# A change to a kernel

A Trainium2 kernel in Tile for eight cores. Each change is traced through the code before it is run; then its result is given, and at the end why.

## The inputs

From the reference program:

~~~python
kernel_name = 'mk_seq_postln_d2_jaxref_r8_b4c302'
~~~

The reference program's inputs, by name, type and shape, before any split over the cores:

~~~text
L0_attn_x: bfloat16 [2, 512, 512]
L0_attn_Wqkv: bfloat16 [512, 384]
L0_attn_bqkv: bfloat16 [384]
L0_attn_Wo: bfloat16 [128, 512]
L0_attn_bo: bfloat16 [512]
L0_ffn_ln_w: bfloat16 [512]
L0_ffn_gate_w: bfloat16 [1792, 512]
L0_ffn_up_w: bfloat16 [1792, 512]
L0_ffn_down_w: bfloat16 [512, 1792]
L1_attn_w_qkv: bfloat16 [768, 512]
L1_attn_b_qkv: bfloat16 [768]
L1_attn_w_o: bfloat16 [512, 512]
L1_attn_b_o: bfloat16 [512]
L1_ffn_gate_w: bfloat16 [513, 3]
L1_ffn_gate_b: bfloat16 [3]
L1_ffn_w1: bfloat16 [3, 512, 512]
L1_ffn_b1: bfloat16 [3, 512]
L1_ffn_w2: bfloat16 [3, 512, 512]
L1_ffn_b2: bfloat16 [3, 512]
~~~

## The kernel

This version passes the check below. Lines that stand in the diff are not repeated here, as marked.

~~~python
import numpy as np
import concourse.bass as bass
from concourse import mybir
from concourse.masks import make_identity
BF = mybir.dt.bfloat16
F32 = mybir.dt.float32
A = mybir.AluOpType
ACT = mybir.ActivationFunctionType
AX = mybir.AxisListType.X
EPS = 1e-5
GROUPS = [list(range(8))]
C_COS, C_SIN, C_TXT, C_VIS, C_BM, C_B0, C_W = 0, 16, 32, 33, 34, 42, 50
def input_shard_spec():
    return {"L0_attn_x": ("core_a", None, None)}
def core_table():
    t = np.zeros((8, 128, C_W), dtype=np.float32)
    inv = 1.0 / 10000.0 ** (np.arange(0, 16, 2, dtype=np.float32) / 16.0)
    nv = int(512 * 0.3)
    for c in range(8):
        pos = (c % 4) * 128 + np.arange(128, dtype=np.float32)
        ang = (pos[:, None] * inv[None, :]).astype(np.float32)
        t[c, :, C_COS:C_COS + 16] = np.repeat(np.cos(ang), 2, axis=1)
        s = np.sin(ang)
        t[c, :, C_SIN:C_SIN + 16] = np.stack([-s, s], axis=-1).reshape(128, 16)
        t[c, :, C_TXT] = (pos >= nv) / (float(512 - nv) * 512.0)
        t[c, :, C_VIS] = (pos < nv) / (float(nv) * 512.0)
        for r in range(8):
# ... lines 28 to 33 stand in the diff
    PE, DVE, SC, GP = nc.tensor, nc.vector, nc.scalar, nc.gpsimd
    table = nc.inline_tensor(core_table().reshape(8 * 128, C_W), name="core_table")
    ET = mybir.EngineType
    with tc.tile_pool(name="sb", bufs=1) as sb, \
            tc.tile_pool(name="wk", bufs=2) as wk, \
# ... lines 39 to 53 stand in the diff
            for _ in range(n):
                PE.matmul(dst, junk[:, 0:128], junk[:, 0:cols] if rhs is None else rhs, start=True, stop=True)
        x = ins["L0_attn_x"]
        xT = sb.tile([128, 4, 512], BF, name="xT")
        xoT = sb.tile([128, 4, 128], BF, name="xoT")
        wqk0 = sb.tile([128, 4, 256], BF, name="wqk0")
        wv0 = sb.tile([128, 4, 128], BF, name="wv0")
        wo0 = sb.tile([128, 512], BF, name="wo0")
        cst = sb.tile([128, C_W], F32, name="cst")
        rows = sb.tile([1, 1792], BF, name="rows")
        R_BO0, R_BQKV1, R_BO1 = 0, 512, 1280
        rows2 = sb.tile([1, 1536], BF, name="rows2")
        b1c = sb.tile([4, 3, 128], BF, name="b1c")
        colsrc = sb.tile([4, 128], BF, name="colsrc")
        lnsrc = sb.tile([4, 128], BF, name="lnsrc")
        dmy = sb.tile([128, 1], F32, name="dmy")
        nhalf = sb.tile([128, 2], F32, name="nhalf")
        DVE.memset(nhalf[:], -0.5)
        gw = sb.tile([128, 4, 3], BF, name="gw")
        grow = sb.tile([1, 8], BF, name="grow")
        wq_ = ins["L0_attn_Wqkv"].rearrange("(k p) f -> p k f", p=128)
        nc.sync.dma_start_transpose(out=xT[:], in_=x[0])
        nc.scalar.dma_start(out=wqk0[:], in_=wq_[:, :, 0:256])
        GP.dma_start(out=colsrc[0:3, :], in_=ins["L0_attn_bqkv"].rearrange("(a p) -> a p", p=128))
        GP.dma_start(out=lnsrc[:], in_=ins["L0_ffn_ln_w"].rearrange("(a p) -> a p", p=128))
        nc.scalar.dma_start(out=wv0[:], in_=wq_[:, :, 256:384])
        nc.scalar.dma_start(out=wo0[:], in_=ins["L0_attn_Wo"][:, :])
        SC.activation(dmy[:], nhalf[:, 0:1], ACT.Exp)
        GP.dma_start(out=rows[:, R_BO0:R_BO0 + 512], in_=ins["L0_attn_bo"].rearrange("(a f) -> a f", a=1))
        GP.dma_start(out=rows[:, R_BQKV1:R_BQKV1 + 768], in_=ins["L1_attn_b_qkv"].rearrange("(a f) -> a f", a=1))
        GP.dma_start(out=rows[:, R_BO1:R_BO1 + 512], in_=ins["L1_attn_b_o"].rearrange("(a f) -> a f", a=1))
        GP.dma_start(out=cst[:], in_=table[bass.ds(nc.gpsimd.partition_id() * 128, 128), :])
        GP.dma_start(out=b1c[:], in_=ins["L1_ffn_b1"].rearrange("e (t f) -> t e f", f=128))
        GP.dma_start(out=rows2[:, :], in_=ins["L1_ffn_b2"].rearrange("e f -> (e f)").rearrange("(a f) -> a f", a=1))
        GP.dma_start(out=gw[:], in_=ins["L1_ffn_gate_w"][0:512, :].rearrange("(k p) e -> p k e", p=128))
        GP.dma_start(out=grow[:, 0:3], in_=ins["L1_ffn_gate_w"][512:513, :])
        GP.dma_start(out=grow[:, 3:6], in_=ins["L1_ffn_gate_b"].rearrange("(a f) -> a f", a=1))
        NG = [(0, 896), (896, 896)]
        ND = [(0, 1024), (1024, 512), (1536, 256)]
        gT, uT, dT = [], [], []
        for g, (o, n) in enumerate(NG):
            t = sb.tile([128, 4, n], BF, name=f"gT{g}")
            nc.sync.dma_start_transpose(out=t[:], in_=ins["L0_ffn_gate_w"][o:o + n, :])
            gT.append(t)
            t = sb.tile([128, 4, n], BF, name=f"uT{g}")
            nc.sync.dma_start_transpose(out=t[:], in_=ins["L0_ffn_up_w"][o:o + n, :])
            uT.append(t)
        for g, (o, n) in enumerate(ND):
            t = sb.tile([128, n // 128, 512], BF, name=f"dT{g}")
            nc.sync.dma_start_transpose(out=t[:], in_=ins["L0_ffn_down_w"][:, o:o + n])
            dT.append(t)
        wqkv1 = sb.tile([128, 4, 768], BF, name="wqkv1")
        nc.sync.dma_start_transpose(out=wqkv1[:], in_=ins["L1_attn_w_qkv"][:, :])
        wo1 = sb.tile([128, 4, 512], BF, name="wo1")
        nc.sync.dma_start_transpose(out=wo1[:], in_=ins["L1_attn_w_o"][:, :])
        ones1 = sb.tile([1, 128], BF, name="ones1")
        DVE.memset(ones1[:], 1.0)
        onesf = sb.tile([128, 128], F32, name="onesf")
        DVE.memset(onesf[:], 1.0)
        row0f = sb.tile([128, 128], F32, name="row0f")
        DVE.memset(row0f[:], 0.0)
        DVE.memset(row0f[0:1, :], 1.0)
        maskq = sb.tile([128, 128], BF, name="maskq")
        DVE.memset(maskq[:], 0.0)
        GP.affine_select(out=maskq[:], in_=maskq[:], pattern=[[-1, 128]], compare_op=A.is_ge,
                         fill=-1e30, base=0, channel_multiplier=1)
        BW = 98
        snd = sb.tile([128, 8, BW], BF, name="snd")
        rcv = sb.tile([128, 8, BW], BF, name="rcv")
        qm = sb.tile([128, 8, 4, 32], BF, name="qm")
        GP.memset(qm[:], 0.0)
        zk = sb.tile([128, 8, 224], BF, name="zk")
        GP.memset(zk[:], 0.0)
        GP.memset(snd[:, :, 80:81], 1.0)
        GP.memset(snd[:, :, 97:98], 1.0)
        ecst = sb.tile([128, 4], F32, name="ecst")
        GP.memset(ecst[:], float(np.e))
        Lp = sb.tile([128, 8], F32, name="Lp")
        GP.memset(Lp[:], -1e30)
        gs = sb.tile([128, 8], F32, name="gs")
        GP.memset(gs[:], 0.0)
        ind = sb.tile([4, 4, 128], BF, name="ind")
        GP.tensor_copy(ind[:], idn[0:4, 0:4].unsqueeze(2).to_broadcast([4, 4, 128]))
        def layernorm_stats(ys, n, k):
            st = wk.tile([128, 2, 6], F32, name=f"st{k}", tag="st")
            for h in range(2):
                DVE.bn_stats(st[:, h, :], ys[h])
            mv = wk.tile([128, 2], F32, name=f"mv{k}", tag="mv")
            DVE.bn_aggr(mv[:], st[:].rearrange("p a b -> p (a b)"))
            ve = wk.tile([128, 2], F32, name=f"ve{k}", tag="ve")
            DVE.tensor_scalar(ve[:, 0:1], mv[:, 1:2], 1.0, EPS, A.mult, A.add)
# ... lines 145 to 155 stand in the diff
            for h in range(2):
                tp = mm2((128, 2, 128), BF, name=f"tp{k}{h}")
                for c in range(2):
                    PE.transpose(tp[:, c, :], src[:, (2 * h + c) * 128:(2 * h + c + 1) * 128], idn[:])
                if scale is None:
                    (SC.copy if h else DVE.tensor_copy)(dst[:, 2 * h:2 * h + 2, :], tp[:])
                    continue
                for c in range(2 * h, 2 * h + 2):
                    if h == 0:
# ... lines 165 to 273 stand in the diff
            for t in range(n // 128):
                for h in range(2):
# ... lines 276 to 286 stand in the diff
        x2 = sb.tile([128, 512], BF, name="x2")
# ... lines 288 to 299 stand in the diff
            s4 = src.rearrange("p (h i t) -> p h i t", i=8, t=2)
            cosb = cst[:, C_COS:C_COS + 16].unsqueeze(1).to_broadcast([128, nh, 16])
            sinb = cst[:, C_SIN:C_SIN + 16].rearrange("p (i t) -> p i t", t=2)
            ta = sb.tile([128, nh, 16], F32, name=f"ra{k}")
            tb = sb.tile([128, nh, 8, 2], F32, name=f"rb{k}")
            DVE.tensor_tensor(ta[:], s3, cosb, A.mult)
            for t in range(2):
                DVE.tensor_tensor(tb[:, :, :, t], s4[:, :, :, 1 - t],
                                  sinb[:, :, t].unsqueeze(1).to_broadcast([128, nh, 8]), A.mult)
            return ta, tb
        ka, kb = rope(kvp[:, 0:128], 8, "k")
        GP.tensor_tensor(snd[:, :, 64:80], ka[:], kb[:].rearrange("p h i t -> p h (i t)"), A.add)
        for hf, eng in ((0, GP), (1, DVE)):
            qa, qb = rope(qp[:, 256 * hf:256 * hf + 256], 16, f"q{hf}")
            eng.tensor_tensor(snd[:, 4 * hf:4 * hf + 4, 0:64].rearrange("p s (j d) -> p s j d", d=16),
                              qa[:].rearrange("p (s j) d -> p s j d", j=4),
                              qb[:].rearrange("p (s j) i t -> p s j (i t)", j=4), A.add)
        (recv,) = cc.sems
        inc = cc.remote_dma_broadcast_einops(rcv[:], snd[:], remote_sem=recv, rearrange="R p S f -> S p R f")
        cc.wait_inc(recv, inc, acquire=[rcv[:]])
        cc1.__exit__(None, None, None)
        DVE.tensor_copy(zk[:, 0:4, 96:113], rcv[:, 0:4, 64:81])
        DVE.tensor_copy(qm[:, 0:4, :, 0:16], rcv[:, 0:4, 0:64].rearrange("p r (j d) -> p r j d", d=16))
        GP.tensor_copy(zk[:, 4:8, 96:113], rcv[:, 4:8, 64:81])
        GP.tensor_copy(qm[:, 4:8, :, 0:16], rcv[:, 4:8, 0:64].rearrange("p r (j d) -> p r j d", d=16))
        w1, w2 = [], []
        for w, nm, lst in ((ins["L1_ffn_w1"], "w1", w1), (ins["L1_ffn_w2"], "w2", w2)):
            for e in range(3):
                t = sb.tile([128, 4, 512], BF, name=f"{nm}_{e}")
                GP.tensor_copy(t[0:1, 0, 0:1], rcv[0:1, 7, 0:1])
                nc.sync.dma_start(out=t[:], in_=w[e].rearrange("(k p) f -> p k f", p=128))
                lst.append(t)
        snd2 = sb.tile([128, 8, 64], BF, name="snd2")
        rcv2 = sb.tile([128, 8, 64], BF, name="rcv2")
# ... lines 334 to 352 stand in the diff
                return 2 if units[u][1] >= 2 else 1
            def s_mm(u, p):
                if p >= parts(u):
                    return
                b, i = units[u]
                n = (i + 1) * 128
                S = big(name="S")
                nh = 4 // parts(u)
                w = min(n, 512) if i >= 2 else 512 // (4 if i == 0 else 2)
                heads = S[:].rearrange("p a k -> p (a k)")[:, 0:nh * (512 if i >= 2 else w)].rearrange(
                    "p (j k) -> p j k", j=nh)[:, :, 0:n]
                Sg[u, p] = heads
                lhs = QT[b][:, i * 128:(i + 1) * 128]
                if i >= 2:
                    for jj in range(nh):
                        PE.matmul(heads[:, jj, :], lhs, KB[b][:, nh * p + jj, 0:n], start=True, stop=False)
                        PE.matmul(heads[:, jj, i * 128:n], idn[:], maskq[:], start=False, stop=True)
                    return
                per = 4 if i == 0 else 2
                for j0 in range(0, nh, per):
                    PE.matmul(heads[:, j0:j0 + per, i * 128:n], idn[:],
                              maskq[:].unsqueeze(1).to_broadcast([128, per, 128]), start=True, stop=False)
                    for jj in range(j0, j0 + per):
                        for kk in range(i + 1):
                            c = slice(kk * 128, (kk + 1) * 128)
                            PE.matmul(heads[:, jj, c], lhs, KB[b][:, nh * p + jj, c],
                                      start=False, stop=jj == j0 + per - 1 and kk == i)
            def s_max(u, p):
                if p >= parts(u):
                    return
                b, i = units[u]
                nh = 4 // parts(u)
# ... lines 385 to 419 stand in the diff
                                  rcv[:, 4 * b + kk, 81:98], start=kk == 0, stop=kk == i)
            def norm(b):
                o3 = ovt[b][:, 0:272].rearrange("p (a d) -> p a d", d=17)
                ri = wk.tile([128, 16], F32, name="ri", tag="ri")
# ... lines 424 to 460 stand in the diff
        with tc.collective(replica_groups=GROUPS, shared_outs=[rcv2[:]], sems=1) as cc:
            (recv,) = cc.sems
# ... lines 463 to 469 stand in the diff
        hpa, hpb = big(name="hpa"), big(name="hpb")
# ... lines 471 to 482 stand in the diff
        x3T = sb.tile([128, 4, 128], BF, name="x3T")
        transpose4(x3, x3T, "x3")
        absum = sb.tile([128, 1], F32, name="absum")
        DVE.tensor_reduce(absum[:], x3[:], axis=AX, op=A.add, apply_absolute_value=True)
        hTs = [sb.tile([128, 512], BF, name=f"hT{e}") for e in range(3)]
        ORDER = (0, 2, 1)
        def gemm1(e, cs):
            for c in cs:
                for t in range(4):
# ... lines 492 to 498 stand in the diff
        DVE.tensor_tensor(lg[:, 0:3], lgp[:, 0:3], gcon[:, 3:6], A.add)
        DVE.tensor_scalar(lg[:, 3:5], cst[:, C_TXT:C_TXT + 2], absum[:], None, A.mult)
        gemm1(0, (2, 3))
        SC.activation(hTs[0][:], hps[0], ACT.Tanh)
        gx = acc1((128, 8), F32, name="gx")
        PE.matmul(gx[:, 0:2], onesf[:], lg[:, 3:5], start=True, stop=True)
        PE.matmul(gx[:, 2:5], row0f[:], lg[:, 0:3], start=True, stop=True)
        DVE.tensor_copy(gs[:, 0:5], gx[:, 0:5])
        gr = sb.tile([128, 8, 8], F32, name="gr")
        with tc.collective(replica_groups=GROUPS, shared_outs=[gr[:]], sems=1) as cc:
            (recv,) = cc.sems
            inc = cc.remote_dma_broadcast_einops(gr[:], gs[:], remote_sem=recv, repeat="R p f -> S p R f")
            cc.wait_inc(recv, inc, acquire=[gr[:]])
        gemm1(2, range(4))
        th = sb.tile([128, 512], F32, name="th")
        SC.activation(th[:], hps[2], ACT.Tanh, scale=0.5)
        DVE.scalar_tensor_tensor(hTs[2][:], th[:], 1.0, hps[2], A.add, A.mult)
        gemm1(1, range(4))
        SC.activation(hTs[1][:], hps[1], ACT.Gelu)
        eps = {0: mm2(name="ep0"), 2: mm2(name="ep2")}
        for e in (0, 2):
# ... lines 520 to 526 stand in the diff
                PE.matmul(e1[h], hTs[1][:, t * 128:(t + 1) * 128], w2[1][:, t, H[h]], start=False, stop=t == 3)
        gsel = sb.tile([128, 5, 8], F32, name="gsel")
        gt = sb.tile([128, 8], F32, name="gt")
        DVE.tensor_tensor(gsel[:, 0:2, :], gr[:, :, 0:2].rearrange("p r f -> p f r"),
                          cst[:, C_BM:C_BM + 8].unsqueeze(1).to_broadcast([128, 2, 8]), A.mult)
        DVE.tensor_tensor(gsel[:, 2:5, :], gr[:, :, 2:5].rearrange("p r f -> p f r"),
                          cst[:, C_B0:C_B0 + 8].unsqueeze(1).to_broadcast([128, 3, 8]), A.mult)
        DVE.tensor_reduce(gt[:, 0:5], gsel[:], axis=AX, op=A.add)
        ratio = sb.tile([128, 2], F32, name="ratio")
        DVE.tensor_scalar(ratio[:, 0:1], gt[:, 1:2], 1e-8, None, A.add)
        DVE.reciprocal(ratio[:, 1:2], ratio[:, 0:1])
        DVE.tensor_tensor(ratio[:, 0:1], ratio[:, 1:2], gt[:, 0:1], A.mult)
        L1 = sb.tile([128, 3], F32, name="L1")
        DVE.scalar_tensor_tensor(Lp[:, 0:3], gcon[:, 0:3], ratio[:, 0:1], lg[:, 0:3], A.mult, A.add)
        DVE.scalar_tensor_tensor(L1[:], gcon[:, 0:3], ratio[:, 0:1], gt[:, 2:5], A.mult, A.add)
        so = sb.tile([128, 8], F32, name="so")
        DVE.max(so[:], Lp[:])
        df = sb.tile([128, 4], F32, name="df")
        DVE.tensor_scalar(df[:, 0:3], so[:, 0:3], so[:, 0:1], None, A.subtract)
        ge = sb.tile([128, 4], F32, name="ge")
        GP.tensor_tensor(ge[:, 0:3], ecst[:, 0:3], df[:, 0:3], A.pow)
        bt = sb.tile([128, 4], F32, name="bt")
        DVE.tensor_tensor(bt[:, 0:2], L1[:, 0:1].to_broadcast([128, 2]), L1[:, 1:3], A.is_ge)
        DVE.tensor_tensor(bt[:, 2:3], L1[:, 1:2], L1[:, 2:3], A.is_ge)
        wins = sb.tile([128, 4], F32, name="wins")
        DVE.tensor_tensor(wins[:, 0:1], bt[:, 0:1], bt[:, 1:2], A.add)
        DVE.scalar_tensor_tensor(wins[:, 1:2], bt[:, 2:3], 1.0, bt[:, 0:1], A.add, A.subtract)
        DVE.scalar_tensor_tensor(wins[:, 2:3], bt[:, 1:2], -1.0, bt[:, 2:3], A.mult, A.subtract)
        DVE.tensor_scalar(wins[:, 2:3], wins[:, 2:3], 2.0, None, A.add)
        sel = sb.tile([128, 2, 3], F32, name="sel")
        DVE.tensor_scalar(sel[:, 0, :], wins[:, 0:3], 2.0, None, A.is_equal)
        DVE.tensor_scalar(sel[:, 1, :], wins[:, 0:3], 1.0, None, A.is_equal)
        DVE.tensor_scalar(sel[:, :, 2], sel[:, :, 2], 0.5, None, A.mult)
        gm = sb.tile([128, 4], F32, name="gm")
        DVE.tensor_reduce(gm[:, 0:1], ge[:, 0:3], axis=AX, op=A.add)
        DVE.scalar_tensor_tensor(gm[:, 1:2], ge[:, 0:1], 1.0, ge[:, 1:2], A.mult, A.add)
        DVE.scalar_tensor_tensor(gm[:, 2:3], gm[:, 0:1], 1e-8, gm[:, 1:2], A.mult, A.add)
        DVE.reciprocal(gm[:, 3:4], gm[:, 2:3])
        ce = sb.tile([128, 8], F32, name="ce")
        DVE.tensor_scalar(ce[:, 3:6], sel[:, 1, :], ge[:, 1:2], None, A.mult)
        DVE.scalar_tensor_tensor(ce[:, 3:6], sel[:, 0, :], ge[:, 0:1], ce[:, 3:6], A.mult, A.add)
        DVE.tensor_scalar(ce[:, 0:3], ce[:, 3:6], gm[:, 3:4], None, A.mult)
        acc = x3
        for e in (0, 2):
            nacc = sb.tile([128, 512], F32, name=f"acc{e}")
            DVE.scalar_tensor_tensor(nacc[:], eps[e][:], ce[:, e:e + 1], acc[:], A.mult, A.add)
            acc = nacc
        y3 = [sb.tile([128, 256], F32, name=f"y3{h}") for h in range(2)]
        for h in range(2):
            DVE.scalar_tensor_tensor(y3[h][:], e1[h], ce[:, 1:2], acc[:, H[h]], A.mult, A.add)
        y3 = [t[:] for t in y3]
        mv, rs = layernorm_stats(y3, 1, 3)
        x4 = sb.tile([128, 512], BF, name="x4")
        normalize(x4, y3, mv, rs, 0)
        og = sb.tile([128, 8, 512], BF, name="og")
        with tc.collective(replica_groups=GROUPS, shared_outs=[og[:]], sems=1) as cc:
            (recv,) = cc.sems
            inc = cc.remote_dma_broadcast_einops(og[:], x4[:], remote_sem=recv, repeat="R p f -> S p R f")
            cc.wait_inc(recv, inc, acquire=[og[:]])
        nc.sync.dma_start(out=out.rearrange("b (r p) f -> p (b r) f", p=128), in_=og[:])
~~~

## The check

Each version is built for the chip and then run in the instruction-level simulator with its race detector on. The run must end, and the outputs must be finite and agree with the reference within bounds. A version can fail by a data race, a semaphore race, a deadlock, NaN or inf, wrong values, a read of memory that it has not written, or a refusal by the build. The simulator fills memory that was never written with NaN and refuses most reads of bytes that still belong to an earlier tile. Tile gives a tile its slot at its first write; tiles of one tag take their slots in the order in which the code first writes them, while other ready work may be reordered; a deadlock over slots is found when the kernel is built. The race detector takes semaphore waits and drains, with what follows from them, as order. Queue order serves between TensorE's matmuls and transposes, except in the row-tile case below; on another engine it does not order a compute instruction's write after an earlier compute instruction's read, whatever the distance. It also counts as data races, when nothing orders them, two engines on one PSUM bank and 32-partition quadrant, reads included; two matmuls from different row tiles of one tiling mode into one bank and quadrant; and two Pool instructions in which different Q7 cores both read or both write the same 16 partitions, the cores being counted from each operand's start partition. A wait on an engine's compute instruction covers its earlier compute instructions. Most reads of SBUF or PSUM bytes last written under another tensor's name are refused, padding included.

## Change 1, to the kernel above

~~~diff
--- before.py
+++ after.py
@@ -28,6 +28,87 @@
             t[c, :, C_BM + r] = float(r // 4 == c // 4)
             t[c, :, C_B0 + r] = float(r == 4 * (c // 4))
     return t
+UNITS = [(0, 0), (0, 2), (0, 1), (0, 3), (1, 0), (1, 3), (1, 2), (1, 1)]
+WEIGHTS = dict(k=6.41, S=4.18, m=2.54, q=3.69, qe=3.95, T=2.85, pv=2.62, n=99, w=0.07)
+LAT = 0.18
+def attention_order(units, W):
+    ops = {}
+    def op(name, eng, dur, deps=(), alloc=None, frees=None, key=0.0):
+        ops[name] = dict(eng=eng, dur=dur, deps=list(deps), alloc=alloc, frees=frees, key=key)
+    c = 1 / 1950.0
+    first = {}
+    for u, (b, i) in enumerate(units):
+        for kk in range(i + 1):
+            first.setdefault((b, kk), u)
+    for b in range(2):
+        u0 = min(u for u, (bb, _) in enumerate(units) if bb == b)
+        op(("prep", b), "D" if b == 0 else "P", 0.25 if b == 0 else 0.55)
+        op(("q0", b), "T", 512 * c, [("prep", b)], alloc="mm", key=u0 - W["k"])
+        op(("q0e", b), "AD", (0.478, 0.331), [("q0", b)], frees=("q0", b), key=u0 - W["k"])
+        for i in range(4):
+            op(("k", b, i), "T", 512 * c, [("prep", b)], alloc="mm", key=first[b, i] - W["k"] - 0.01)
+            op(("ke", b, i), "AD", (0.478, 0.331), [("k", b, i)], frees=("k", b, i), key=first[b, i] - W["k"] - 0.01)
+    for u, (b, i) in enumerate(units):
+        np_ = 2 if i >= 2 else 1
+        n = (i + 1) * 128
+        scols = {0: 1024, 1: 1536, 2: 1024, 3: 1280}[i]
+        mdur = {0: 0.6, 1: 1.13, 2: 0.865, 3: 1.13}[i]
+        for p in range(np_):
+            op(("S", u, p), "T", scols * c, [("q0e", b)] + [("ke", b, k) for k in range(i + 1)], alloc="S",
+               key=u - W["S"] + 0.5 * p)
+            op(("max", u, p), "D", mdur, [("S", u, p)], frees=("S", u, p), key=u + 0.5 * p - W["m"])
+        op(("qt", u), "T", 128 * c, [("max", u, p) for p in range(np_)], alloc="mm", key=u - W["q"])
+        op(("qe", u), "A", 0.158, [("qt", u)], frees=("qt", u), key=u - W["qe"])
+        per = {0: 4, 1: 2}.get(i, 1)
+        for j in range(0, 4, per):
+            w = per * n
+            op(("T", u, j), "T", w * c, [("qe", u)], alloc="mm", key=u + 0.2 * j - W["T"])
+            op(("exp", u, j), "A", 0.052 + 0.00083 * w, [("T", u, j)], frees=("T", u, j), key=u + 0.2 * j)
+        for g in range(0, 4, max(per, 2)):
+            gs = max(per, 2)
+            op(("aff", u, g), "P", 0.579 if gs == 4 else 0.351, [("exp", u, j) for j in range(g, g + gs, per)],
+               key=u + 0.2 * g)
+            op(("pv", u, g), "T", gs * (i + 1) * 0.026, [("aff", u, g)], key=u + W["pv"] + 0.2 * g)
+    for b in range(2):
+        last = [("pv", u, g) for u, (bb, i) in enumerate(units) if bb == b for g in range(0, 4, 4 if i == 0 else 2)]
+        op(("norm", b), "D", 0.75, last, key=99 if b else W["n"])
+    bufs = {"mm": 3, "S": 2}
+    allocs = {t: [] for t in bufs}
+    free_t = {e: 0.0 for e in "TDAP"}
+    done, freed, order = {}, {}, []
+    todo = dict(ops)
+    while todo:
+        best = None
+        for nme, o in todo.items():
+            if any(d not in done for d in o["deps"]):
+                continue
+            if o["alloc"]:
+                al = allocs[o["alloc"]]
+                k = len(al) - bufs[o["alloc"]]
+                if k >= 0 and al[k] not in freed:
+                    continue
+                fr = freed[al[k]] + 0.1 if k >= 0 else 0.0
+            else:
+                fr = 0.0
+            for e in o["eng"]:
+                dur = o["dur"] if not isinstance(o["dur"], tuple) else o["dur"]["AD".index(e)]
+                t = max([free_t[e], fr] + [done[d][0] + (0 if done[d][1] == e else LAT) for d in o["deps"]])
+                end = t + dur
+                rank = (max(t, free_t[e]) + W["w"] * o["key"], end)
+                if best is None or rank < best[0]:
+                    best = (rank, nme, e, t, end)
+        assert best is not None, list(todo)[:5]
+        _, nme, e, t, end = best
+        o = todo.pop(nme)
+        done[nme] = (end, e)
+        free_t[e] = end
+        if o["alloc"]:
+            allocs[o["alloc"]].append(nme)
+        if o["frees"]:
+            freed[o["frees"]] = end
+        order.append((t, nme, e))
+    order.sort(key=lambda x: x[0])
+    return order, max(v[0] for v in done.values())
 def kernel(tc, ins, outs):
     nc = tc.nc
     out = outs[0]
@@ -39,15 +120,14 @@
             tc.tile_pool(name="ps", bufs=1, space=bass.MemoryType.PSUM) as ps, \
             tc.manual_schedule(engines={ET.PE, ET.DVE, ET.Activation, ET.Pool}):
         def mm2(shape=(128, 512), dt=F32, name="mm"):
-            return ps.tile(list(shape), dt, name=name, tag="mm", bufs=2)
+            return ps.tile(list(shape), dt, name=name, tag="mm", bufs=3)
         def big(shape=(128, 2, 512), dt=F32, name="big"):
             return ps.tile(list(shape), dt, name=name, tag="big", bufs=2)
-        def one(shape=(128, 512), dt=F32, name="one"):
-            return ps.tile(list(shape), dt, name=name, tag="one", bufs=1)
         def acc1(shape=(128, 512), dt=F32, name="acc1"):
             return ps.tile(list(shape), dt, name=name, tag="acc1", bufs=1)
         junk = sb.tile([128, 512], BF, name="junk")
         nc.vector.memset(junk[:], 0.0)
+        tok0 = (nc.vector.partition_id() % 4) * 128
         idn = sb.tile([128, 128], BF, name="idn")
         make_identity(nc, idn[:])
         def warm(n, dst, cols, rhs=None):
@@ -145,11 +225,11 @@
             if n > 1:
                 DVE.tensor_scalar(ve[:, 1:2], mv[:, 1:2], 1.0 + EPS, EPS * EPS, A.mult, A.add)
             rs = wk.tile([128, 4], F32, name=f"rs{k}", tag="rs")
-            GP.tensor_tensor(rs[:, 0:n], ve[:, 0:n], nhalf[:, 0:n], A.pow)
-            DVE.scalar_tensor_tensor(rs[:, 2:2 + n], rs[:, 0:n], -1.0, mv[:, 0:1].to_broadcast([128, n]),
-                                     A.mult, A.mult)
+            for c in reversed(range(n)):
+                GP.tensor_tensor(rs[:, c:c + 1], ve[:, c:c + 1], nhalf[:, 0:1], A.pow)
             return mv, rs
         def normalize(dst, ys, mv, rs, c_):
+            DVE.scalar_tensor_tensor(rs[:, 2 + c_:3 + c_], rs[:, c_:c_ + 1], -1.0, mv[:, 0:1], A.mult, A.mult)
             SC.activation(dst[:, 256:512], ys[1], ACT.Identity, scale=rs[:, c_:c_ + 1], bias=rs[:, 2 + c_:3 + c_])
             DVE.tensor_scalar(dst[:, 0:256], ys[0], mv[:, 0:1], rs[:, c_:c_ + 1], A.subtract, A.mult)
         def transpose4(src, dst, k, scale=None):
@@ -165,109 +245,117 @@
                         DVE.tensor_scalar(dst[:, c, :], tp[:, c, :], scale[:, c:c + 1], None, A.mult)
                     else:
                         SC.activation(dst[:, c, :], tp[:, c - 2, :], ACT.Identity, scale=scale[:, c:c + 1])
-        jt = acc1(name="jt")
-        warm(10, jt[:], 512)
+        H = [slice(0, 256), slice(256, 512)]
+        jt = big(name="jt")[:, 0, :]
+        warm(10, jt, 512)
         colp = mm2((128, 8), BF, name="colp")
         PE.transpose(colp[:, 0:3], colsrc[0:3, :], idn[0:3, 0:3])
         col = sb.tile([128, 8], F32, name="col")
         DVE.tensor_copy(col[:, 0:3], colp[:, 0:3])
         bvb = sb.tile([128, 128], BF, name="bvb")
-        tok0 = (nc.vector.partition_id() % 4) * 128
         DVE.tensor_copy(xoT[:], xT[:, :, bass.ds(tok0, 128)])
-        qTp = one((128, 128), F32, name="qTp")
-        kTp = big(name="kTp")
-        warm(1, jt[:], 512)
+        warm(1, jt, 512)
+        kTp = [mm2((128, 256), F32, name=f"kTp{h}") for h in range(2)]
+        kT = sb.tile([128, 512], BF, name="kT")
         for h in range(2):
             for c in range(4):
-                PE.matmul(kTp[:, h, 0:256], wqk0[:, c, 128:256], xT[:, c, 256 * h:256 * h + 256], start=c == 0,
-                          stop=c == 3)
+                PE.matmul(kTp[h][:], wqk0[:, c, 128:256], xT[:, c, H[h]], start=c == 0, stop=c == 3)
+        qTp = acc1((128, 128), F32, name="qTp")
         for c in range(4):
             PE.matmul(qTp[:], wqk0[:, c, 0:128], xoT[:, c, :], start=c == 0, stop=c == 3)
-        kT = sb.tile([128, 512], BF, name="kT")
-        SC.activation(kT[:, 0:256], kTp[:, 0, 0:256], ACT.Identity, bias=col[:, 1:2])
-        DVE.tensor_scalar(kT[:, 256:512], kTp[:, 1, 0:256], col[:, 1:2], None, A.add)
+        SC.activation(kT[:, 0:256], kTp[0][:], ACT.Identity, bias=col[:, 1:2])
+        DVE.tensor_scalar(kT[:, 256:512], kTp[1][:], col[:, 1:2], None, A.add)
         qT = sb.tile([128, 128], BF, name="qT")
         SC.activation(qT[:], qTp[:], ACT.Identity, bias=col[:, 0:1])
         DVE.tensor_copy(bvb[:], col[:, 2:3].to_broadcast([128, 128]))
-        vp = mm2(name="vp")
-        for t in range(4):
+        vp = big(name="vp")[:, 0, :]
+        def vmm(t):
             for c in range(4):
                 PE.matmul(vp[:, t * 128:(t + 1) * 128], xT[:, c, t * 128:(t + 1) * 128], wv0[:, c, :],
                           start=c == 0, stop=c == 3)
-        s0 = mm2((128, 512), F32, name="s0")
-        PE.matmul(s0[:], qT[:], kT[:], start=True, stop=True)
+        vmm(0)
+        s0 = big(name="s0")[:, 0, :]
+        PE.matmul(s0, qT[:], kT[:], start=True, stop=True)
         m0 = sb.tile([128, 4], F32, name="m0")
         sc0 = 1.0 / float(np.sqrt(128.0))
-        DVE.tensor_reduce(m0[:, 0:1], s0[:], axis=AX, op=A.max)
+        DVE.tensor_reduce(m0[:, 0:1], s0, axis=AX, op=A.max)
         DVE.tensor_scalar(m0[:, 1:2], m0[:, 0:1], -sc0, None, A.mult)
         p0 = sb.tile([128, 512], BF, name="p0")
-        SC.activation(p0[:], s0[:], ACT.Exp, bias=m0[:, 1:2], scale=sc0, accum_out=m0[:, 2:3])
-        lnp = one((128, 8), BF, name="lnp")
+        SC.activation(p0[:], s0, ACT.Exp, bias=m0[:, 1:2], scale=sc0, accum_out=m0[:, 2:3])
+        for t in range(1, 4):
+            vmm(t)
+        lnp = mm2((128, 8), BF, name="lnp")
         PE.transpose(lnp[:, 0:4], lnsrc[:], idn[0:4, 0:4])
         DVE.tensor_copy(col[:, 3:7], lnp[:, 0:4])
         v0 = sb.tile([128, 4, 128], BF, name="v0")
-        DVE.tensor_copy(v0[:].rearrange("p a b -> p (a b)"), vp[:])
-        y0t = big(name="y0p")
-        y0 = [y0t[:, 0, 0:256], y0t[:, 1, 0:256]]
-        H = [slice(0, 256), slice(256, 512)]
+        DVE.tensor_copy(v0[:].rearrange("p a b -> p (a b)"), vp)
+        y0 = [acc1((128, 256), F32, name="y0a"), mm2((128, 256), F32, name="y0b")]
+        y0 = [t[:] for t in y0]
         for h in range(2):
             PE.matmul(y0[h], ones1[:], rows[:, R_BO0 + 256 * h:R_BO0 + 256 * h + 256], start=True, stop=False)
             PE.matmul(y0[h], bvb[:], wo0[:, H[h]], start=False, stop=False)
             for c in range(2):
                 PE.matmul(y0[h][:, c * 128:(c + 1) * 128], xoT[:, 2 * h + c, :], idn[:], start=False, stop=False)
-        warm(4, jt[:], 512, kT[:])
+        jt = big(name="jt")[:, 0, :]
+        warm(3, jt, 512, kT[:])
         DVE.reciprocal(m0[:, 3:4], m0[:, 2:3])
         p0n = sb.tile([128, 512], BF, name="p0n")
         DVE.tensor_scalar(p0n[:], p0[:], m0[:, 3:4], None, A.mult)
         pT0 = sb.tile([128, 4, 128], BF, name="pT0")
-        ptp = big((128, 2, 8, 128), BF, name="ptp")
+        for h in range(2):
+            ptp = mm2((128, 2, 128), BF, name=f"ptp{h}")
+            for t in range(2):
+                PE.transpose(ptp[:, t, :], p0n[:, (2 * h + t) * 128:(2 * h + t + 1) * 128], idn[:])
+            (SC.copy if h else DVE.tensor_copy)(pT0[:, 2 * h:2 * h + 2, :], ptp[:])
+        SC.activation(dmy[:], pT0[:, 3, 0:1], ACT.Silu)
+        oTp = big(name="oTp")[:, 0, 0:128]
         for t in range(4):
-            PE.transpose(ptp[:, t // 2, t % 2, :], p0n[:, t * 128:(t + 1) * 128], idn[:])
-        DVE.tensor_copy(pT0[:, 0:2, :], ptp[:, 0, 0:2, :])
-        SC.copy(pT0[:, 2:4, :], ptp[:, 1, 0:2, :])
-        SC.activation(dmy[:], pT0[:, 3, 0:1], ACT.Silu)
-        oTp = one((128, 128), F32, name="oTp")
-        for t in range(4):
-            PE.matmul(oTp[:], v0[:, t, :], pT0[:, t, :], start=t == 0, stop=t == 3)
+            PE.matmul(oTp, v0[:, t, :], pT0[:, t, :], start=t == 0, stop=t == 3)
         oT = sb.tile([128, 128], BF, name="oT")
-        DVE.tensor_copy(oT[:], oTp[:])
+        DVE.tensor_copy(oT[:], oTp)
         for h in range(2):
             PE.matmul(y0[h], oT[:], wo0[:, H[h]], start=False, stop=True)
-        warm(11, jt[:], 512, p0n[:])
+        warm(8, jt, 512, p0n[:])
         mv, rs = layernorm_stats(y0, 2, 0)
         nx = sb.tile([128, 512], BF, name="nx")
         normalize(nx, y0, mv, rs, 1)
         nxT = sb.tile([128, 4, 128], BF, name="nxT")
         transpose4(nx, nxT, "nx", scale=col[:, 3:7])
-        warm(1, jt[:], 512, p0n[:])
+        warm(1, jt, 512, p0n[:])
         x1 = sb.tile([128, 512], BF, name="x1")
         normalize(x1, y0, mv, rs, 0)
-        grp = one((128, 8), F32, name="grp")
+        grp = mm2((128, 8), F32, name="grp")
         PE.matmul(grp[:, 0:6], ones1[:], grow[:, 0:6], start=True, stop=True)
         gcon = sb.tile([128, 8], F32, name="gcon")
         DVE.tensor_copy(gcon[:, 0:6], grp[:, 0:6])
         DVE.tensor_scalar(rows2[:, 1024:1536], rows2[:, 1024:1536], 2.0, None, A.mult)
-        y1 = [one(name="y1a")[:, 0:256], acc1(name="y1b")[:, 0:256]]
+        y1 = [mm2(name="y1a")[:, 0:256], acc1(name="y1b")[:, 0:256]]
         aT = sb.tile([128, 14, 128], BF, name="aT")
-        first = True
+        def gemm_gu(dst, w, t0, nt):
+            for t in range(nt):
+                for c in range(4):
+                    PE.matmul(dst[:, t * 128:(t + 1) * 128], w[:, c, (t0 + t) * 128:(t0 + t + 1) * 128],
+                              nxT[:, c, :], start=c == 0, stop=c == 3)
         for g, (o, n) in enumerate(NG):
-            for t0, nt in ((0, 4), (4, 3)):
-                gp = big((128, 2, 512), F32, name="gp")
+            parts = [(0, 4), (4, 3)]
+            gps = []
+            for t0, nt in parts:
+                gps.append(big(name="gp"))
+                gemm_gu(gps[-1][:, 0, :], gT[g], t0, nt)
+                if g == 0:
+                    gemm_gu(gps[-1][:, 1, :], uT[g], t0, nt)
+            if g == 0:
+                for h in range(2):
+                    PE.matmul(y1[h], idn[:], x1[:, H[h]], start=True, stop=False)
+            for (t0, nt), gp in zip(parts, gps):
+                if g:
+                    gemm_gu(gp[:, 1, :], uT[g], t0, nt)
                 w_ = nt * 128
-                for w, half in ((gT[g], 0), (uT[g], 1)):
-                    for t in range(nt):
-                        for c in range(4):
-                            PE.matmul(gp[:, half, t * 128:(t + 1) * 128],
-                                      w[:, c, (t0 + t) * 128:(t0 + t + 1) * 128],
-                                      nxT[:, c, :], start=c == 0, stop=c == 3)
                 sg = wk.tile([128, 512], F32, name="sg", tag="sg")
                 SC.activation(sg[:, 0:w_], gp[:, 0, 0:w_], ACT.Silu)
                 a0 = 7 * g + t0
-                DVE.tensor_tensor(aT[:, a0:a0 + nt, :].rearrange("p a b -> p (a b)"), sg[:, 0:w_], gp[:, 1, 0:w_], A.mult)
-                if first:
-                    for h in range(2):
-                        PE.matmul(y1[h], idn[:], x1[:, H[h]], start=True, stop=False)
-                    first = False
+                DVE.tensor_tensor(aT[:, a0:a0 + nt, :].rearrange("p a b -> p (a b)"), sg[:, 0:w_],
+                                  gp[:, 1, 0:w_], A.mult)
         SC.activation(dmy[:], aT[:, 13, 0:1], ACT.Exp)
         ti = 0
         for g, (o, n) in enumerate(ND):
@@ -276,11 +364,11 @@
                     PE.matmul(y1[h], aT[:, ti, :], dT[g][:, t, H[h]], start=False, stop=ti == 13)
                 ti += 1
         kvp = big(name="kvp")[:, 0, :]
-        qpt = big(name="qp")
-        qp, jt = qpt[:, 0, :], qpt[:, 1, :]
+        qp = big(name="qp")[:, 0, :]
+        jt = mm2(name="jt")[:]
         PE.matmul(kvp[:, 0:256], ones1[:], rows[:, R_BQKV1 + 512:R_BQKV1 + 768], start=True, stop=False)
         PE.matmul(qp, ones1[:], rows[:, R_BQKV1:R_BQKV1 + 512], start=True, stop=False)
-        warm(9, jt, 512, dT[2][:, 1, :])
+        warm(6, jt, 512, dT[2][:, 1, :])
         mv, rs = layernorm_stats(y1, 1, 1)
         cc1 = tc.collective(replica_groups=GROUPS, shared_outs=[rcv[:]], sems=1)
         cc = cc1.__enter__()
@@ -288,12 +376,12 @@
         normalize(x2, y1, mv, rs, 0)
         x2T = sb.tile([128, 4, 128], BF, name="x2T")
         transpose4(x2, x2T, "x2")
-        warm(1, jt, 512, x2[:])
         for c in range(4):
             PE.matmul(kvp[:, 0:256], x2T[:, c, :], wqkv1[:, c, 512:768], start=False, stop=c == 3)
         for c in range(4):
             PE.matmul(qp, x2T[:, c, :], wqkv1[:, c, 0:512], start=False, stop=c == 3)
-        warm(9, jt, 512, x2T[:].rearrange("p a b -> p (a b)"))
+        jt = acc1(name="jt")[:]
+        warm(20, jt, 512, x2T[:].rearrange("p a b -> p (a b)"))
         SC.copy(snd[:, :, 81:97], kvp[:, 128:256].rearrange("p (s d) -> p s d", d=16))
         def rope(src, nh, k):
             s3 = src.rearrange("p (h d) -> p h d", d=16)
@@ -334,19 +422,17 @@
         if True:
             KB = [sb.tile([128, 4, 512], BF, name=f"KB{b}") for b in range(2)]
             QT = [sb.tile([128, 512], BF, name=f"QT{b}") for b in range(2)]
-            def k_tr(b, i, eng):
+            def k_tr(b, i):
                 t = mm2((128, 4, 128), BF, name="ktr")
                 for j in range(4):
                     PE.transpose(t[:, j, :], zk[:, 4 * b + i, 96 - 32 * j:224 - 32 * j], idn[:])
-                d = KB[b][:, :, i * 128:(i + 1) * 128]
-                (SC.copy if eng else DVE.tensor_copy)(d, t[:])
-            def q0_tr(b, i0, ni, eng):
+                return KB[b][:, :, i * 128:(i + 1) * 128], t[:]
+            def q0_tr(b):
                 t = mm2((128, 512), BF, name="q0tr")
-                for i in range(ni):
-                    PE.transpose(t[:, i * 128:(i + 1) * 128], qm[:, 4 * b + i0 + i].rearrange("p j d -> p (j d)"), idn[:])
-                d = QT[b][:, i0 * 128:(i0 + ni) * 128]
-                (SC.copy if eng else DVE.tensor_copy)(d, t[:, 0:ni * 128])
-            units = [(0, 0), (0, 1), (0, 2), (0, 3), (1, 1), (1, 2), (1, 3), (1, 0)]
+                for i in range(4):
+                    PE.transpose(t[:, i * 128:(i + 1) * 128], qm[:, 4 * b + i].rearrange("p j d -> p (j d)"), idn[:])
+                return QT[b][:], t[:]
+            units = UNITS
             NU = len(units)
             ovt, Sg, qas, pT = {}, {}, {}, {}
             def parts(u):
@@ -385,35 +471,38 @@
                 DVE.tensor_reduce(qm[:, 4 * b + i, nh * p:nh * p + nh, 16], Sg[u, p], axis=AX, op=A.max, negate=True)
             def q_tr(u):
                 b, i = units[u]
-                qat = one((128, 128), BF, name="qat")
+                qat = mm2((128, 128), BF, name="qat")
                 PE.transpose(qat[:], qm[:, 4 * b + i].rearrange("p j d -> p (j d)"), idn[:])
+                return qat
+            def q_ev(u, qat):
                 qas[u] = wk.tile([128, 128], BF, name="qas", tag="qas", bufs=3)
                 SC.copy(qas[u][:], qat[:])
             def t_mm(u, j):
                 b, i = units[u]
                 n = (i + 1) * 128
-                if j == 0:
-                    pT[u] = wk.tile([128, 4, 512], BF, name="pT", tag="pT", bufs=3)
                 per = {0: 4, 1: 2}.get(i, 1)
-                if j % per:
-                    return
                 T = mm2(name="T")
                 Th = T[:].rearrange("p (j k) -> p j k", j=per)[:, :, 0:n]
                 for jj in range(per):
                     for kk in range(i + 1):
                         PE.matmul(Th[:, jj, kk * 128:(kk + 1) * 128], KB[b][:, j + jj, kk * 128:(kk + 1) * 128],
                                   qas[u][:], start=True, stop=True)
+                return Th, per, n
+            def t_exp(u, j, Th, per, n):
+                if u not in pT:
+                    pT[u] = wk.tile([128, 4, 512], BF, name="pT", tag="pT", bufs=4)
                 SC.activation(pT[u][:, j:j + per, 0:n], Th, ACT.Exp, scale=0.25)
-                if (j + per) % 2 == 0:
-                    lo = j + per - max(per, 2)
-                    d = pT[u][:, lo:j + per, i * 128:n]
-                    GP.affine_select(out=d, in_=d, pattern=[[0, j + per - lo], [1, 128]], compare_op=A.is_ge,
-                                     fill=0.0, base=0, channel_multiplier=-1)
-            def pv(u):
+            def aff(u, g):
+                b, i = units[u]
+                gs = 4 if i == 0 else 2
+                d = pT[u][:, g:g + gs, i * 128:(i + 1) * 128]
+                GP.affine_select(out=d, in_=d, pattern=[[0, gs], [1, 128]], compare_op=A.is_ge,
+                                 fill=0.0, base=0, channel_multiplier=-1)
+            def pv(u, g):
                 b, i = units[u]
                 if b not in ovt:
                     ovt[b] = acc1(name=f"ov{b}")
-                for j in range(4):
+                for j in range(g, g + (4 if i == 0 else 2)):
                     for kk in range(i + 1):
                         o = (4 * i + j) * 17
                         PE.matmul(ovt[b][:, o:o + 17], pT[u][:, j, kk * 128:(kk + 1) * 128],
@@ -424,37 +513,32 @@
                 DVE.reciprocal(ri[:], o3[:, :, 16])
                 DVE.tensor_tensor(snd2[:, 4 * b:4 * b + 4, :].rearrange("p r (j d) -> p (r j) d", d=16),
                                   o3[:, :, 0:16], ri[:].unsqueeze(2).to_broadcast([128, 16, 16]), A.mult)
-            k_tr(0, 0, 0)
-            q0_tr(0, 0, 4, 1)
-            k_tr(0, 1, 0)
-            s_mm(0, 0)
-            k_tr(0, 2, 1)
-            extra = {0: [lambda: k_tr(0, 3, 1), lambda: k_tr(1, 0, 0)], 1: [lambda: k_tr(1, 1, 0)],
-                     2: [lambda: q0_tr(1, 0, 4, 1), lambda: k_tr(1, 2, 0)], 3: [lambda: k_tr(1, 3, 1)]}
-            for u in range(NU + 2):
-                if u < NU:
-                    s_max(u, 0)
-                    s_max(u, 1)
-                if 2 <= u <= NU:
-                    t_mm(u - 1, 0)
-                    t_mm(u - 1, 1)
-                if u + 1 < NU:
-                    s_mm(u + 1, 0)
-                if u == 1:
-                    t_mm(u - 1, 0)
-                    t_mm(u - 1, 1)
-                if 1 <= u <= NU:
-                    t_mm(u - 1, 2)
-                    t_mm(u - 1, 3)
-                if u + 1 < NU:
-                    s_mm(u + 1, 1)
-                if u < NU:
-                    q_tr(u)
-                for f in extra.get(u, []):
-                    f()
-                if u >= 2:
-                    pv(u - 2)
-                if u == NU:
+            ev = {}
+            order, _ = attention_order(UNITS, WEIGHTS)
+            for _, (kind, *a), eng in order:
+                if kind == "q0":
+                    ev["q", a[0]] = q0_tr(a[0])
+                elif kind == "k":
+                    ev[tuple(a)] = k_tr(*a)
+                elif kind in ("q0e", "ke"):
+                    (SC.copy if eng == "A" else DVE.tensor_copy)(*ev["q", a[0]] if kind == "q0e" else ev[tuple(a)])
+                elif kind == "S":
+                    s_mm(*a)
+                elif kind == "max":
+                    s_max(*a)
+                elif kind == "qt":
+                    ev["qt", a[0]] = q_tr(a[0])
+                elif kind == "qe":
+                    q_ev(a[0], ev["qt", a[0]])
+                elif kind == "T":
+                    ev["T", a[0], a[1]] = t_mm(*a)
+                elif kind == "exp":
+                    t_exp(*a, *ev["T", a[0], a[1]])
+                elif kind == "aff":
+                    aff(*a)
+                elif kind == "pv":
+                    pv(*a)
+                elif kind == "norm" and a[0] == 0:
                     norm(0)
             SC.activation(dmy[:], pT[7][:, 0, 0:1], ACT.Gelu)
             norm(1)
@@ -463,7 +547,7 @@
             inc = cc.remote_dma_broadcast_einops(rcv2[:], snd2[:], remote_sem=recv, rearrange="R p S f -> S p R f")
             cc.wait_inc(recv, inc, acquire=[rcv2[:]])
         aoT = sb.tile([128, 4, 128], BF, name="aoT")
-        y2 = [one(name="y2a")[:, 0:256], acc1(name="y2b")[:, 0:256]]
+        y2 = [mm2(name="y2a")[:, 0:256], acc1(name="y2b")[:, 0:256]]
         for h in range(2):
             PE.matmul(y2[h], ones1[:], rows[:, R_BO1 + 256 * h:R_BO1 + 256 * h + 256], start=True, stop=False)
             PE.matmul(y2[h], idn[:], x2[:, H[h]], start=False, stop=False)
@@ -471,12 +555,11 @@
         hps, jt = [hpa[:, 0, :], hpa[:, 1, :], hpb[:, 0, :]], hpb[:, 1, :]
         for e in range(3):
             PE.matmul(hps[e], b1c[:, e, :], ind[:].rearrange("p a b -> p (a b)"), start=True, stop=False)
-        warm(2, jt, 512, pT[7][:, 0, 0:128].unsqueeze(1).to_broadcast([128, 4, 128]))
         transpose4(rcv2[:].rearrange("p r f -> p (r f)"), aoT, "ao")
         for c in range(4):
             for h in range(2):
                 PE.matmul(y2[h], aoT[:, c, :], wo1[:, c, H[h]], start=False, stop=c == 3)
-        warm(11, jt, 512, aoT[:].rearrange("p a b -> p (a b)"))
+        warm(7, jt, 512, aoT[:].rearrange("p a b -> p (a b)"))
         mv, rs = layernorm_stats(y2, 1, 2)
         x3 = sb.tile([128, 512], BF, name="x3")
         normalize(x3, y2, mv, rs, 0)
@@ -492,7 +575,7 @@
                     o = slice(t * 128, (t + 1) * 128)
                     PE.matmul(hps[e][:, o], w1[e][:, c, o], x3T[:, c, :], start=False, stop=t == 3 and c == 3)
         gemm1(0, (0, 1))
-        lgp = one((128, 8), F32, name="lgp")
+        lgp = mm2((128, 8), F32, name="lgp")
         for c in range(4):
             PE.matmul(lgp[:, 0:3], x3T[:, c, :], gw[:, c, :], start=c == 0, stop=c == 3)
         lg = sb.tile([128, 8], F32, name="lg")
@@ -520,7 +603,7 @@
             PE.matmul(eps[e][:], ones1[:], rows2[:, e * 512:(e + 1) * 512], start=True, stop=False)
             for t in range(4):
                 PE.matmul(eps[e][:], hTs[e][:, t * 128:(t + 1) * 128], w2[e][:, t, :], start=False, stop=t == 3)
-        e1 = [one(name="ep1a")[:, 0:256], acc1(name="ep1b")[:, 0:256]]
+        e1 = [mm2(name="ep1a")[:, 0:256], acc1(name="ep1b")[:, 0:256]]
         for h in range(2):
             PE.matmul(e1[h], ones1[:], rows2[:, 512 + 256 * h:768 + 256 * h], start=True, stop=False)
             for t in range(4):
~~~

### Trace

1. Hunks in order.
 - Adds `UNITS`, `WEIGHTS` and `attention_order`, a Python model that yields an emission order.
 - PSUM tags: "mm" goes from 2 to 3 buffers and "one" is removed; `tok0` moves up.
 - `layernorm_stats` and `normalize`: pow per column, and the bias column moves into `normalize`.
 - Layer 0 attention: `jt`, `vp`, `s0`, `oTp` become "big"; `kTp`, `lnp`, `ptp`, half of `y0` become "mm"; `qTp` and `y0a` become "acc1".
 - FFN: both gate tiles are issued before the activations.
 - QKV: `kvp` and `qp` are two "big" tiles; `jt` is "mm", then "acc1".
 - Attention: transposes and evacuations are split, emission is driven by `order`, `pT` goes to 4 buffers.
 - Tail: `y2a`, `lgp`, `ep1a` become "mm"; some warm-ups shrink or go.

2. PSUM space. Before: mm 2 + big 2×2 banks + one 1 + acc1 1 = 8 banks. After: mm 3 + big 4 + acc1 1 = 8 banks of 2 KiB. It fits exactly, and no tile of a tag is larger than before.

3. Layer norm. For `n=2` the loop writes `rs[:, 1]`, then `rs[:, 0]`, each reading `nhalf[:, 0:1]`, which holds -0.5. `normalize(nx,...,1)` writes `rs[:, 3:4]` from `rs[:, 1:2]`; `normalize(x1,...,0)` writes `rs[:, 2:3]`. Both are inside the four columns and precede their ScalarE bias read. For `n=1`, only column 0 is written and only `c_=0` is asked for. Every operand is in SBUF, so Pool touches no PSUM. Both pow operands and outputs start at partition 0, so each Q7 core keeps its own 16 partitions.

4. Layer 0 slots, "big": `jt`, `vp`, `s0`, second `jt`, `oTp`. `s0` needs the first `jt` finished, and its last writer `warm(1, jt, ...)` is earlier on PE. The second `jt` needs `vp` or `s0`, whose readers (the `v0` copy, the Exp) need only earlier PE work, `vmm(3)` being issued before. `oTp` takes the other slot while the second `jt` lives on.
 "mm": `colp`, `kTp0`, `kTp1`, `lnp`, `y0b`, `ptp0`, `ptp1`, `tp`s, `grp`. `y0b` holds one slot to `x1`; two remain for the transposes, each with a prompt reader. "acc1": `qTp` is read by the `qT` activation before `y0a` must write. No cycle.

5. Accumulation bits. The Trainium skill's PSUM page states that `first_mm` clears the bits of a whole bank. Does `vmm` break a group? Each `t` finishes its four chunks before the next `start`, and `s0` is in another bank. `y0a` and `y0b` have one start each, in separate banks. Data of finished groups stays, so the sums hold.

6. FFN. Trip g=0 writes two `gp` tiles, gate and up, then `y1`. `y1a` needs an mm slot and `y1b` needs `y0a` released, which the `x1` normalize does earlier. Trip g=1 takes the slots after the Silu and multiply of g=0, already emitted and independent of later PE work. Second part: `a0 = 7+4 = 11`, `nt = 3`, ending at index 13. The list `parts` is later rebound by `def parts(u)` before `s_mm` runs, so no name clash.

7. QKV. `kvp` and `qp` take both big slots after g=1. `y1a` plus `jt` leave one mm slot for `tp`; `jt` ends with `warm(6)` on PE, so a second opens. The acc1 `jt` waits for `normalize(x2...)`, already emitted. Safe.

8. Emission coverage. Every kind but "prep" has an arm; `norm(1)` follows the loop. i=0: T j=0, one aff of 4, one pv of 4. i=1: T j=0,2, aff g=0,2. i=2,3: T j=0..3, aff g=0,2. All heads are covered. An op's start exceeds its dependencies' ends, and the sort is by start, so each tile and dictionary entry exists before use. `S` depends on `q0e`, so `s_max` overwrites `qm[..., 16]` only after `q0_tr` of that batch read it. Values match the old scheme.

9. mm and S slots. The model waits for the tile 3 (or 2) allocations back to be freed, and the freeing op starts earlier. Emission therefore puts each evacuation before the allocation that needs it.

10. Slots the model omits: "acc1" for `ov0`/`ov1`. `norm(0)` has key 99, adding 6.93 to its rank, so it is placed after `max(7)` on VectorE. PE's first `pv(4,0)` must wait for `norm(0)`. Does a cycle form? It does if `S(7,0)`, needed by `max(7)`, stands behind `pv(4,0)` on PE. Keys: S(7) 2.82, `pv(4)` 6.62, so S wins any tie by about 0.27. Rough times: max work before S(7)'s slot (`max(6,0)` end) puts S(7) near 12.5 to 13.5. For `pv(4)`, `max(4)` ends near 9, T(3) and its four exps of 0.477 go first, then exp(4) and aff(4): ready near 12.5. PE demand ahead of it by then is about 2.6 transposes + 6.6 S + 2.9 T + 1.0 pv(0-3), some 13 or more, against 12 available, so `pv(4)` is queued later still. The estimate favours S(7) first, with little margin.

11. `pT` with 4 slots: exp(4) needs `pv(0)` finished, exp(5) needs `pv(1)`. A stall of ScalarE would hold mm slots and could block PE before that pv. `pv(0)` is ready near 5 with key 2.62, while exp(4) comes near 11. T runs are held back by three mm slots and exps about twice as long as their matmuls, so PE gaps exist for early pvs. `qas` with 3: qe(u) needs T(u-3) done, a distance the keys (-3.95 against -2.85) keep. Not provable by hand, but likely ordered.

12. Tail. mm holds `y2a` with two `tp`s, later `ep0`, `ep2`, `ep1a`: exactly three, with `lgp` read before. acc1: `y2b`, `gx`, `ep1b`, each read before the next must write. The removed `warm` read only; no wait goes with it. The extra `pT` slot adds 4 KiB per partition, small growth.

13. Weighing. No certain race or illegal operand appears. The one live risk is a slot deadlock at build from `ov1` or `pT`, as the order model ignores both tags. The riskiest new access is `pv(4,0)` writing `ov1`; the key in `op(("S", u, p), ...)` that puts S(7,0) ahead of it is what closes it, by estimate. The forecast is a pass.

Verdict before the run: it passes the check (chance of passing: 68 in 100).

### Result

The version deadlocked.

~~~text
concourse.bass_interp.DeadlockException: Deadlock detected!
Tile pT_871 (needed by I-872, InstActivation from kernel.py::494) is waiting for a slot of tag 'pT' (without tag= or offset=, a tile's tag is its name) of pool 'wk' (bufs=4); all of that tag's slots are held by pT_733, pT_780, pT_805, pT_852.
Tile qat_893 (needed by I-894, InstMatmult from kernel.py::475) is waiting for a slot of tag 'mm' of pool 'ps' (bufs=3); all of that tag's slots are held by T_855, T_866, T_874.
If the tiles on a line above must be live at the same time, raise bufs= for their tag or give some of them another tag.
Core 0, ins I-890, InstActivation from kernel.py::494 deadlocked waiting for instruction I-872, InstActivation from kernel.py::494 to start in instruction I-890
Core 0, ins I-891, InstActivation from kernel.py::494 deadlocked waiting for instruction I-890, InstActivation from kernel.py::494 to start in instruction I-891
Core 0, ins I-892, InstTensorScalarAffineSelect from kernel.py::499 deadlocked waiting for instruction I-872, InstActivation from kernel.py::494 to complete in instruction I-892
Core 0, ins I-892, InstTensorScalarAffineSelect from kernel.py::499 deadlocked waiting for instruction I-890, InstActivation from kernel.py::494 to complete in instruction I-892
Core 0, ins I-896, InstMatmult from kernel.py::488 deadlocked waiting for instruction I-894, InstMatmult from kernel.py::475 to start in instruction I-896
Core 0, ins I-897, InstMatmult from kernel.py::488 deadlocked waiting for instruction I-896, InstMatmult from kernel.py::488 to start in instruction I-897
Core 0, ins I-897, InstMatmult from kernel.py::488 deadlocked waiting for instruction I-894, InstMatmult from kernel.py::475 to start in instruction I-897
Core 0, ins I-898, InstMatmult from kernel.py::488 deadlocked waiting for instruction I-896, InstMatmult from kernel.py::488 to start in instruction I-898
Core 0, ins I-898, InstMatmult from kernel.py::488 deadlocked waiting for instruction I-894, Inst
~~~

## Trying a fix

Step 11: I-872 at the head of ScalarE awaits pT_871's slot; T_855, T_866 and T_874 keep "mm" full behind it, so I-894 for qat_893 holds TensorE before the pv that frees a pT. `attention_order` also ignores "qas" and the step-10 "acc1" handover; both are mended.

~~~diff
--- before.py
+++ after.py
@@ -69,5 +69,6 @@
             op(("aff", u, g), "P", 0.579 if gs == 4 else 0.351, [("exp", u, j) for j in range(g, g + gs, per)],
                key=u + 0.2 * g)
-            op(("pv", u, g), "T", gs * (i + 1) * 0.026, [("aff", u, g)], key=u + W["pv"] + 0.2 * g)
+            op(("pv", u, g), "T", gs * (i + 1) * 0.026, [("aff", u, g)] + [("norm", 0)] * b,
+               key=u + W["pv"] + 0.2 * g)
     for b in range(2):
         last = [("pv", u, g) for u, (bb, i) in enumerate(units) if bb == b for g in range(0, 4, 4 if i == 0 else 2)]
@@ -476,5 +477,5 @@
                 return qat
             def q_ev(u, qat):
-                qas[u] = wk.tile([128, 128], BF, name="qas", tag="qas", bufs=3)
+                qas[u] = wk.tile([128, 128], BF, name="qas", tag="qas", bufs=8)
                 SC.copy(qas[u][:], qat[:])
             def t_mm(u, j):
@@ -491,5 +492,5 @@
             def t_exp(u, j, Th, per, n):
                 if u not in pT:
-                    pT[u] = wk.tile([128, 4, 512], BF, name="pT", tag="pT", bufs=4)
+                    pT[u] = wk.tile([128, 4, 512], BF, name="pT", tag="pT", bufs=8)
                 SC.activation(pT[u][:, j:j + per, 0:n], Th, ACT.Exp, scale=0.25)
             def aff(u, g):
~~~

Eight units get eight pT and eight qas tiles, so neither tag waits. `norm(0)` needs only batch 0 and is emitted before any pv of batch 1, so ov1's wait points backwards, as the modelled mm and big waits do. SBUF grows by 17.25 KiB to roughly 199 of about 208 KiB per partition, the main new risk. The order of late ops shifts, but data dependencies stay tracked. A hidden fault outside attention remains possible; a pass is likely. Chance of passing: 83 in 100.

The patched version passed the check.

The run confirms that the patched version builds and passes the simulator check; it was not run on a chip. The patch cures the fault. It gives up 17.25 KiB of SBUF per partition. No run tested a hunk alone, so the "qas" slots and the `("norm", 0)` dependency are not proven necessary. That dependency makes the model respect the single "acc1" slot. Limiting pT inside `attention_order` is another place to mend.

## Why change 1 failed

A slot comes free only after the tile's last reader, here the unit's last `pv`. `attention_order` limits only `bufs = {"mm": 3, "S": 2}`, so its order may start a further unit's exp while four pT tiles are still live. Before the change, the hand-written loop called `pv(u - 2)` in the trip that handled the exps of unit u - 1, which kept the distance within three slots.

On a chip. The build stops while the instructions are being ordered, so no program exists and nothing reaches a chip.

The trace in hindsight. Step 11 found the cycle and then dismissed it. It closed the question with "likely ordered" from rough times, assuming that TensorE gaps would let early pvs through, without checking which operation the ranking prefers.

The printed keys show it. A pv has `u + W["pv"] + 0.2 * g`, that is u + 2.62 for g=0; a T has `u + 0.2 * j - W["T"]`, which is u - 2.85 for j=0. At equal start times pv(0,0) at 2.62 loses to T(4,0) at 1.15 and even to T(5,0) at 2.15. At a tie the ranking therefore lets a pv fall behind the T of a unit four or five later while pT has four slots, and no pT limit in the model prevents it. The message does not name units, so this pair shows the preference and need not be the one that blocked.

Step 9 is true of the model but incomplete: an evacuation emitted earlier still cannot run if its own output lacks a slot. Step 12's "read only" is also wrong: the removed `warm` is a matmul that wrote the scratch tile `jt`, though nothing reads that result.

Step 13 named pT but ranked `ov1` as riskiest. The message names no wait for an "acc1" slot. The patched version also orders `norm(0)` before the pvs of batch 1, so its pass does not tell whether `ov1` would have been a danger by itself.

To carry over. When a hand-written scheduling model fixes the emission order across engines, list every tag allocated in the emitted code and check that the model or the data dependencies limit each one that has fewer slots than tiles, including tags written by an evacuation. Where a tag is missing, compare the priority of the operation that frees its slots with those that can run ahead of it.
